# A change to a kernel

A Trainium2 kernel in raw Bass. Each change is traced through the code before it is run; then its result is given, and at the end why.

## The inputs

From the reference program:

~~~python
kernel_name = 'mk_macaron_d1_jaxref_r8_a52be8'
_drawn_inputs = setup_inputs
def setup_inputs(seed: int=0):
    np.random.seed(seed)
    _w = jnp.asarray
    def _L0_attn_setup():
        import jax, jax.numpy as jnp
        import numpy as np
        E = 256
        H = 3
        key = jax.random.key(seed)
        ks = jax.random.split(key, 6)
        B, N = (4, 256)
        x = jax.random.normal(ks[0], (B, N, E), dtype=jnp.float32)
        Wq = jax.random.normal(ks[1], (H, E, E), dtype=jnp.float32) * 0.02
        Wk = jax.random.normal(ks[2], (H, E, E), dtype=jnp.float32) * 0.02
        Wv = jax.random.normal(ks[3], (H, E, E), dtype=jnp.float32) * 0.02
        fc_w = jax.random.normal(ks[4], (E, E), dtype=jnp.float32) * 0.02
        fc_b = jax.random.normal(ks[5], (E,), dtype=jnp.float32) * 0.02
        return {'x': x, 'Wq': Wq, 'Wk': Wk, 'Wv': Wv, 'fc_w': fc_w, 'fc_b': fc_b}
    _L0_attn_in = _L0_attn_setup()
    def _L0_ffn_setup():
        import jax, jax.numpy as jnp
        import numpy as np
        B, S, H = (1, 128, 256)
        F = 128
        E = 16
        K = 2
        NS = 1
        ROUTE_SCALE = 1.0
        key = jax.random.key(seed)
        ks = jax.random.split(key, 8)
        def w(k, shape, fan_in):
            return jax.random.normal(k, shape, jnp.float32) * fan_in ** (-0.5)
        return {'hidden_states': jax.random.normal(ks[0], (B, S, H), jnp.float32), 'gate_w': w(ks[1], (H, E), H), 'expert_bias': jnp.zeros((E,), jnp.float32), 'shared_gate_w': w(ks[2], (H, F * NS), H), 'shared_up_w': w(ks[3], (H, F * NS), H), 'shared_down_w': w(ks[4], (F * NS, H), F * NS), 'experts_gate_up': w(ks[5], (E, H, 2 * F), H), 'experts_down': w(ks[6], (E, F, H), F)}
    _L0_ffn_in = _L0_ffn_setup()
    _d = {'L0_attn_x': _L0_attn_in['x'], 'L0_attn_Wq': _L0_attn_in['Wq'], 'L0_attn_Wk': _L0_attn_in['Wk'], 'L0_attn_Wv': _L0_attn_in['Wv'], 'L0_attn_fc_w': _L0_attn_in['fc_w'], 'L0_attn_fc_b': _L0_attn_in['fc_b'], 'L0_ffn_gate_w': _L0_ffn_in['gate_w'], 'L0_ffn_expert_bias': _L0_ffn_in['expert_bias'], 'L0_ffn_shared_gate_w': _L0_ffn_in['shared_gate_w'], 'L0_ffn_shared_up_w': _L0_ffn_in['shared_up_w'], 'L0_ffn_shared_down_w': _L0_ffn_in['shared_down_w'], 'L0_ffn_experts_gate_up': _L0_ffn_in['experts_gate_up'], 'L0_ffn_experts_down': _L0_ffn_in['experts_down']}
    _x0 = _d['L0_attn_x']
    _d['L0_attn_x'] = jax.random.normal(jax.random.fold_in(jax.random.key(seed), 1), (4, 512, 256), dtype=_x0.dtype)
    del _x0
    return _d
def setup_inputs(seed=0):
    import zlib
    import numpy as np
    out = dict(_drawn_inputs(seed))
    spreads = {'L0_ffn_expert_bias': (0.0, 0.1)}
    factors = {'L0_attn_Wq': 8.0,
     'L0_attn_Wk': 8.0,
     'L0_attn_Wv': 6.719,
     'L0_attn_fc_w': 7.094,
     'L0_attn_fc_b': 4.942}
    for name, (base, spread) in spreads.items():
        noise = np.random.default_rng([zlib.crc32(name.encode()), seed]).standard_normal(out[name].shape)
        drawn = base * np.exp(spread * noise) if base else spread * noise
        out[name] = jnp.asarray(drawn.astype(out[name].dtype))
    for name, factor in factors.items():
        out[name] = (out[name] * factor).astype(out[name].dtype)
    return out
~~~

## The kernel

This version passes the check below. Parts that the changes do not touch are left out, as marked.

~~~python
from contextlib import ExitStack
import numpy as np
import concourse.bass as bass
from concourse import mybir
F32 = mybir.dt.float32
F32R = mybir.dt.float32r
F16 = mybir.dt.float16
I32 = mybir.dt.int32
U32 = mybir.dt.uint32
ALU = mybir.AluOpType
ACT = mybir.ActivationFunctionType
AX = mybir.AxisListType.X
P = 128
BANK = 512
def tiles_per_word(experts):
    return 24 // (experts.bit_length() - 1)
def run(generator):
    for _ in generator:
        pass
def macaron(nc, x_in, w_pack, wq, wk, wv, fc_t, fc_b, gate, bias, pack, out):
    B, N, H = x_in.shape
    T = B * N
    NT = T // P
    TB = N // P
    KH = H // P
    NW = w_pack.shape[0]
    E = NW - 1
    F = P
    HEADS = wq.shape[0]
    TOPK = 2
# ... lines 31 to 37 stand in the diff
    LATE_SPLITS = {1: 14, 3: 15, 5: 16}
    LAST_SPLIT = 13
    FIRST_ROWS = 3
    ROUND = 1.5 * float(P << 23)
    SLOT_TILES = T * TOPK // P + E - 1
    EPS = 1e-5
    WCOLS = KH * 2 * F + H
    GU = 2 * F
    PER_LOAD = 4
    AT_LOADS = -(-SLOT_TILES // PER_LOAD)
    IN_SLAB = "a place in a slab: the expert is at most E - 1 and a rank at most the tokens of all batches"
    BOUNDED = "tile_expert is a count of is_le over E ends, held at E - 1 by a min"
    Q_SCALE = 1.0 / float(np.sqrt(H))
    H_LAG, LAG = 3, 4
    STAGES = 6
    ROWS = 4
    Y_BUFS = PAIRS
    FOLD_STEPS = (12, 24, 36)
    FOLD_LOADS = {8: 1, 16: 2, 28: 3, 40: 4}
    LAST_FOLD_UNIT = 1
    FOLD_PLACE = (0, 1, 0, 1, 0, 0)
    NI = SLOT_TILES
    LATE_T = (B - 1) * TB
    FULL_TILES = (LATE_T * TOPK * P - E * (P - 1)) // P + 1
    EARLY_TILES = LATE_T * TOPK + E - 1
    TILES = (NI, NI)
    BASE = (0, NI)
    DONE = (NI, NI + NI)
    STEPS = (NI + LAG, NI + LAG)
    ROW = H + 16
    SLAB = T + P
    TABLE = ((0, 12, 12), (24, 64, 40))
    SLAB_NORM = {(2, 12 + 2 * i): i for i in range(TB)}
    SLAB_NORM.update({(3, 2 * i): TB + i for i in range(TB)})
    SLAB_NORM.update({(3, (13, 14, 16, 18)[i]): 2 * TB + i for i in range(TB)})
    IN_TURN = ((0, 0), (1, 0), (0, 1), (1, 1), (2, 0), (3, 0), (2, 1), (3, 1))
    SLAB_STORE = {(2, 14 + n): [IN_TURN[n]] for n in range(2 * TB)}
    SLAB_STORE.update({(3, 2 + n): [(TB + IN_TURN[n][0], IN_TURN[n][1])] for n in range(2 * TB)})
    for n in range(2 * TB):
        SLAB_STORE.setdefault((3, (15, 16, 17, 18, 18, 19, 20, 21)[n]), []).append((2 * TB + IN_TURN[n][0], IN_TURN[n][1]))
    ZEROS_AT = (3, 3)
    order = [E] + list(range(E))
    PAIR = 2 * P
    BATCH_PAIRS = N // PAIR
    FRONT_PAIRS = B * BATCH_PAIRS
    units = [(b, h, m) for b in range(B) for h in range(HEADS) for m in range(TB)]
    U = len(units)
    PER_BATCH = HEADS * TB
    BACK_AT = (B - 1) * PER_BATCH + 5
    folds = [(is_v, head) for is_v in (False, True) for head in range(HEADS)]
    pairs_of = [(t, k) for t in range(NT) for k in range(TOPK)]
    def row_value(n):
        return 16 * (n // ROWS + 1)
    y_out_value = [16 * (j // Y_BUFS + 1) for j in range(NI)]
    y_stored = [16 * len(range(i, NI, Y_BUFS)) for i in range(Y_BUFS)]
    pair_value = [16 * (n // PAIRS + 1) for n in range(NT * TOPK)]
    pairs_read = [16 * len(range(i, NT * TOPK, PAIRS)) for i in range(PAIRS)]
    y_put_value = [pairs_read[j % PAIRS] + 16 * (j // PAIRS + 1) for j in range(NI)]
    def put_by(j):
        return [pairs_read[i] + 16 * len(range(i, j, PAIRS)) for i in range(PAIRS)]
    def splits_by(n, on_dve):
        on = sum(i in DVE_SPLITS for i in range(n + 1))
        return on if on_dve else n + 1 - on
    def stage_turn(n):
        return sum(PLACE[i] == PLACE[n] for i in LOADED[:LOADED.index(n) + 1])
    x_rows = x_in.rearrange("b (t p) h -> (b t) p h", p=P)
    out_rows = out.rearrange("b (t p) h -> (b t) p h", p=P)
    xn_dram = nc.dram_tensor("xn_dram", (T, H), F32, kind="Internal").ap()
    y_dram = nc.dram_tensor("y_dram", (NI * P, H), F32, kind="Internal").ap()
    slab_dram = nc.dram_tensor("slab_dram", (E * SLAB + P, ROW), F32, kind="Internal").ap()
    pair_dram = nc.dram_tensor("pair_dram", ((TOPK * NT + NI) * P, H), F32, kind="Internal").ap()
    pair_rows = pair_dram[0:TOPK * T].rearrange("(k t p) h -> t p k h", k=TOPK, p=P)
    xT_dram = nc.dram_tensor("xT_dram", (B - 1, P, KH, N), F32, kind="Internal").ap()
    pe, act, dve, pool, sp = nc.tensor, nc.scalar, nc.vector, nc.gpsimd, nc.sync
    with ExitStack() as ctx:
# ... lines 113 to 144 left out
        before = sbuf("before", [P, P], F16)
# ... lines 146 to 184 left out
        bank = [ctx.enter_context(nc.psum_tensor(f"bank{i}", [P, BANK], F32)) for i in range(8)]
# ... lines 186 to 271 left out
        s_zeroed, s_const, s_small, s_fcb = sem("s_zeroed"), sem("s_const"), sem("s_small"), sem("s_fcb")
# ... lines 273 to 286 left out
        s_logit, s_sigmoid, s_score_t, s_biased = sem("s_logit"), sem("s_sigmoid"), sem("s_score_t"), sem("s_biased")
# ... lines 288 to 326 left out
        def side_pieces(u, b, attn_side, ffn_side):
            if b + 1 < B:
                next(attn_side[b + 1], None)
            else:
                next(ffn_side[b], None)
        def side_pieces_late(u, b, ffn_side):
            if b > 0:
                next(ffn_side[b], None)
        def pe_program():
            bank7_attn = bank7_prev = bank7_score = bank7_base = 0
            def three_pass(dst, lhs, rhs, first=True, last=True):
                n = len(lhs)
                for k in range(n):
                    for i, (l, r) in enumerate(((0, 0), (0, 1), (1, 0))):
                        m = pe.matmul(dst, lhs[k][l], rhs[k][r], start=(first and k == 0 and i == 0),
                                      stop=(last and k == n - 1 and i == 2), skip_group_check=True)
                return m
            def turn(dst, src):
                for k in range(KH):
                    m = pe.transpose(dst[:, k * P:(k + 1) * P], src[:, k * P:(k + 1) * P], ident[:])
                return m
            def wait_bank7():
                if bank7_attn:
                    pe.wait_ge(s_attn_lo, bank7_attn)
                if bank7_prev:
                    pe.wait_ge(s_prev_copy, bank7_prev)
                if bank7_score:
                    pe.wait_ge(s_neg_exp, bank7_score)
                if bank7_base:
                    pe.wait_ge(s_addr, bank7_base)
            def prev_turn(t):
                nonlocal bank7_prev
                pe.wait_ge(s_xn_prev, t + 1)
                wait_bank7()
                bank7_prev = t + 1
                turn(bank[SIDE_BANK], xn_late[t % 2]).then_inc(s_prev_t, 1)
            def prev_router(t):
                pe.wait_ge(s_prev_copy, t + 1)
                wait_bank7()
                for k in range(KH):
                    m = pe.matmul(logits_all[:, t * E:(t + 1) * E], xt32[t % 2][:, k, :], gate_raw[:, k, :],
                                  start=(k == 0), stop=(k == KH - 1), skip_group_check=True)
                m.then_inc(s_prev_router, 1)
            def prev_front(b):
                nonlocal bank7_score
                for q in range(TB + 2):
                    if q >= 2:
                        prev_router(b * TB + q - 2)
                    if 1 <= q <= TB:
                        prev_turn(b * TB + q - 1)
                    if q == TB + 1:
                        bank7_score = b + 1
                    yield
            def front_turn(n):
                dst = bank[n % 2]
                pe.wait_ge(s_row_norm, 2 * n + 2)
                if n >= 2:
                    pe.wait_ge(s_pair_lo, n - 1)
                for q in range(2):
                    for k in range(KH):
                        m = pe.transpose(dst[:, k * PAIR + q * P:k * PAIR + (q + 1) * P],
                                         xn_all[:, 2 * n + q, k * P:(k + 1) * P], ident[:])
                m.then_inc(s_pair_t, 1)
            def late_turn(half):
                dst = bank[LATE_T_BANKS[half]]
                pe.wait_ge(s_row_norm, NT + 2 * half + 2)
                if half == 0:
                    pe.wait_ge(s_g_lo, 2 * B * HEADS)
                else:
                    pe.wait_ge(s_mix_add, NT)
                for q in range(2):
                    for k in range(KH):
                        m = pe.transpose(dst[:, k * PAIR + q * P:k * PAIR + (q + 1) * P],
                                         late_rows[:, 2 * half + q, k * P:(k + 1) * P], ident[:])
                m.then_inc(s_pair_t, 1)
            def front_router(r, b):
                x = front_x[r][b]
                pe.wait_ge(s_pair_lo, (b + 1) * BATCH_PAIRS if r == 0 else FRONT_PAIRS + BATCH_PAIRS)
                if r == 0 and b == 0:
                    pe.wait_ge(s_gate_lo, 1)
                if r == 0 and b >= 2:
                    pe.wait_ge(s_sigmoid, b - 1)
                three_pass(logits_t(r, b), [[gate_sp[:, part, k, :] for part in range(2)] for k in range(KH)],
                           [[x[:, part, k, :] for part in range(2)] for k in range(KH)]).then_inc(s_logit, 1)
            def turn_scores(r, b):
                n = b if r == 0 else B
                pe.wait_ge(s_sigmoid, n + 1)
                if r == 0 and b == B - 1:
                    pe.wait_ge(s_biased, 1)
                for t in range(b * TB, (b + 1) * TB):
                    dst = logits_all[:, t * E:(t + 1) * E] if r == 0 else late_logits[:, t % TB * E:(t % TB + 1) * E]
                    m = pe.transpose(dst, late_score(r, b)[:, t % TB * P:(t % TB + 1) * P],
                                     ident[0:E, 0:E])
                m.then_inc(s_score_t, 1)
            def shared_gu(r, b):
                c = r * B + b
                x = front_x[r][b]
                if r == 0:
                    pe.wait_ge(s_pair_lo, (b + 1) * BATCH_PAIRS)
                elif b < B - 1:
                    pe.wait_ge(s_back_lo, b + 1)
                else:
                    pe.wait_ge(s_pair_lo, FRONT_PAIRS + BATCH_PAIRS)
                if c == 0:
                    pe.wait_ge(s_wlo_dve, 1)
                if r == 0 and b >= EARLY_SHARED:
                    pe.wait_ge(s_hT_lo, DONE[r])
                    pe.wait_ge(s_y_copy, DONE[r])
                    pe.wait_ge(s_act, DONE[r])
                elif r == 1 and b == 0:
                    pe.wait_ge(s_mix_add, LATE_T)
                elif r == 1 and b == 1:
                    pe.wait_ge(s_xt_lo, BASE[1] + FULL_TILES)
                elif r == 1 and b == 2:
                    pe.wait_ge(s_act, BASE[1] + FULL_TILES)
                elif r == 1:
                    pe.wait_ge(s_xt_lo, DONE[1])
                for half, done in ((0, s_sg), (1, s_su)):
                    if c == B and half == 1:
                        pe.wait_ge(s_mix_add, NT)
                    lhs = [[(w_hi, w_lo)[part][:, E * WCOLS + k * GU + half * F:E * WCOLS + k * GU + (half + 1) * F]
                            for part in range(2)] for k in range(KH)]
                    rhs = [[x[:, part, k, :] for part in range(2)] for k in range(KH)]
                    three_pass(bank[shared_banks(r, b)[half]][:], lhs, rhs).then_inc(done, 1)
            def shared_y(r, b, halves=(0, 1)):
                c = r * B + b
                pe.wait_ge(s_slo, c + 1)
                if r == 0 and b == 0:
                    pe.wait_ge(s_pair_lo, FRONT_PAIRS)
                if r == 0 and b >= EARLY_SHARED:
                    pe.wait_ge(s_xt_lo, DONE[r])
                at = E * WCOLS + KH * GU
                for q in range(2 * halves[0], 2 * halves[-1] + 2):
                    if q % 2 == 0 and r == 0 and b == 2:
                        pe.wait_ge(s_ssink, 2 * c - 1 + q // 2)
                    m = three_pass(bank[shared_y_banks(r, b)[q // 2]][:, q % 2 * H:(q % 2 + 1) * H],
                                   [[shared_turned(r, b)[:, part, q * P:(q + 1) * P] for part in range(2)]],
                                   [[w_hi[:, at:at + H], w_lo[:, at:at + H]]])
                    if q % 2 == 1:
                        m.then_inc(s_sy, 1)
            def rank_tokens(r, late):
                pe.wait_ge(s_choice, 2 if late else 1)
                t0, t1 = (SPLIT_AT, NT) if late else (0, SPLIT_AT)
                m = pe.matmul(rank[:, t0:t1, :], before[:], choice[:, t0:t1, :], start=not late, stop=False,
                              skip_group_check=True)
                if late:
                    pe.matmul(rank[:, NT, :], ones[:], half_tile[:], start=False, stop=False, skip_group_check=True)
                for t in range(t0, t1):
                    m = pe.matmul(rank[:, t + 1:NT + 1, :], ones[:],
                                  choice[:, t, :].unsqueeze(1).to_broadcast([P, NT - t, E]), start=False,
                                  stop=(t == NT - 1), skip_group_check=True)
                m.then_inc(s_rank, 1)
            def rank_again(b):
                nonlocal bank7_base
                pe.wait_ge(s_choice, 3 + b)
                if b < B - 1:
                    wait_bank7()
                    bank7_base = b + 1
                else:
                    pe.wait_ge(s_score, 2)
                dst, t0 = rank_batch(b), b * TB
                pe.matmul(dst[:, 0:TB, :], before[:], choice[:, t0:t0 + TB, :], start=True, stop=False,
                          skip_group_check=True)
                for t in range(TB):
# ... lines 491 to 566 left out
            def ffn(r, between, lo=0, hi=NI):
# ... lines 568 to 583 left out
                for s in range(lo, hi + LAG):
                    d, g, v = s - LAG, s - 1, s - H_LAG
                    if lo <= v < hi:
# ... lines 587 to 593 left out
                        if r == 1 and v == 0:
                            pe.wait_ge(s_pair_lo, FRONT_PAIRS + BATCH_PAIRS)
# ... lines 596 to 656 left out
                lhs = [[a_sp[:, part, h, k, f * P:(f + 1) * P] for part in range(2)] for k in range(KH)]
                rhs = [[xT[:, b % 2, part, k, :] for part in range(2)] for k in range(KH)]
                three_pass(bank[G_BANKS[f]][:], lhs, rhs).then_inc(s_g, 1)
            def attn_scores(u, b, h, i):
                keys = slice(i * P, (i + 1) * P)
                if u >= 2:
                    pe.wait_ge(s_exp, u - 1)
                else:
                    pe.wait_ge(s_first_lo, BATCH_PAIRS)
                for k in range(KH):
                    pe.wait_ge(s_g_lo, 2 * (b * HEADS + h) + k + 1)
                    lhs = [[xT[:, b % 2, part, k, keys] for part in range(2)]]
                    rhs = [[g_sp[:, part, k, :] for part in range(2)]]
                    m = three_pass(bank[S_BANKS[u % 2]][:], lhs, rhs, first=(k == 0), last=(k == KH - 1))
                m.then_inc(s_s, 1)
            def attn_values(u, b, h, m):
                keys = slice(m * P, (m + 1) * P)
                if u > 0:
                    pe.wait_ge(s_v_lo, u)
                else:
                    pe.wait_ge(s_ssink, 2 * B)
                pe.wait_ge(s_fold_lo, HEADS + h + 1)
                lhs = [[xT[:, b % 2, part, k, keys] for part in range(2)] for k in range(KH)]
                rhs = [[b_sp[:, part, h, k, :] for part in range(2)] for k in range(KH)]
                three_pass(bank[V_BANK][:, 0:H], lhs, rhs).then_inc(s_v, 1)
            def mix(w):
                b, h, m = units[w]
                i = w % 2
                first, last = (h == 0 and m == 0), (h == HEADS - 1 and m == TB - 1)
                pe.wait_ge(s_e_lo, w + 1)
                pe.wait_ge(s_v_lo, w + 1)
                if w == 0:
                    pe.wait_ge(s_ssink, 2 * (B - 1))
                elif first:
                    pe.wait_ge(s_mix_add, b * TB)
                for q in range(TB):
                    lhs = [[e_sp[:, i, part, q * P:(q + 1) * P] for part in range(2)]]
                    rhs = [[v_sp[:, i, part, :] for part in range(2)]]
                    mm = three_pass(o_tile(q), lhs, rhs, first=(first and q % 2 == 0), last=last)
                    if w == U - 1 and q == 1:
                        mm.then_inc(s_o_last, 1)
                mm.then_inc(s_o, 1)
            def previous_front(b):
                for _ in range(3 if b < B - 1 else 4):
                    yield
                yield from prev_front(b - 1)
                for _ in range(2 if b < B - 1 else 3):
                    yield
                rank_again(b - 1)
                yield
                if b == B - 1:
                    for _ in range(4):
                        yield
                    pack_table(False)
                    yield
            def late_front(s):
                if s == 1:
                    late_turn(0)
                    late_turn(1)
                elif s == 2:
                    front_router(1, B - 1)
                elif s == 3:
                    turn_scores(1, B - 1)
                    shared_y(1, 0)
                    rank_again(B - 1)
                elif s == 6:
                    pack_table(True)
                elif s == 9:
                    shared_gu(1, 1)
                elif s == 10:
                    shared_gu(1, 2)
            pe.wait_ge(s_const, 1)
            front_turn(0)
# ... lines 730 to 741 stand in the diff
            shared_gu(0, 0)
            shared_gu(0, 1)
            pack_experts(0)
            index_tokens(0)
            shared_y(0, 0)
            folded = iter(range(len(folds)))
            def between1(s):
                if s == 1:
                    shared_y(0, 1)
                if s in FOLD_STEPS:
                    fold(next(folded))
            ffn(0, between1)
            shared_gu(0, 2)
            shared_gu(0, 3)
            fold(next(folded))
            shared_y(0, 2)
            shared_y(0, 3)
            first_turn(0)
            fold(next(folded))
            first_g(0, 0)
            first_turn(1)
            first_g(1, 0)
            first_g(0, 1)
            first_g(1, 1)
            attn_side = [None] + [attn_front(b) for b in range(1, B)]
            ffn_side = [None] + [previous_front(b) for b in range(1, B)]
            for u, b, h, m, early, late, nxt in attention_units():
                if early is not None:
                    mix(early)
                if nxt:
                    for f in range(KH):
                        make_g(nxt[0], nxt[1], f)
                if u == 0:
                    attn_values(u, b, h, m)
                attn_scores(u, b, h, m)
                if late is not None:
                    mix(late)
                side_pieces(u, b, attn_side, ffn_side)
                if u > 0:
                    attn_values(u, b, h, m)
                if u == LAST_FOLD_UNIT:
                    fold(next(folded))
                side_pieces_late(u, b, ffn_side)
            run(ffn_side[B - 1])
            for w in MIXED_LATER:
                mix(w)
            shared_gu(1, 0)
            ffn(1, late_front, 0, FULL_TILES)
            def open_late(s):
                if s == FULL_TILES:
                    shared_y(1, 2, (1,))
            shared_y(1, 1)
            shared_y(1, 2, (0,))
            ffn(1, open_late, FULL_TILES)
            shared_gu(1, 3)
            shared_y(1, 3)
        def act_program():
            act.dma_start(gate_raw[:], gate.rearrange("(k p) e -> p k e", p=P)).then_inc(s_small, 16)
            act.dma_start(bias_sb[:], bias).then_inc(s_small, 16)
            def split_weight(n):
                cols = slice(order[n] * WCOLS, (order[n] + 1) * WCOLS)
                act.wait_ge(s_stage[PLACE[n]], 16 * stage_turn(n))
                act.copy(w_hi[:, cols], stages[PLACE[n]]).then_inc(s_whi, 1)
            def prev_front(b):
                for q in range(TB + 2):
                    if 1 <= q <= TB:
                        t = b * TB + q - 1
                        act.wait_ge(s_prev_t, t + 1)
                        if t >= 2:
                            act.wait_ge(s_prev_router, t - 1)
                            act.wait_ge(s_xT[t % 2], 16 * (t // 2))
                        act.copy(xt32[t % 2], bank[SIDE_BANK][:, 0:KH * P].rearrange(
                            "p (k n) -> p k n", k=KH)).then_inc(s_prev_copy, 1)
# ... lines 815 to 827 left out
            def front_hi(r, n):
                half = n % BATCH_PAIRS
                act.wait_ge(s_pair_t, n + 1 if r == 0 else FRONT_PAIRS + half + 1)
                act.copy(front_x[r][n // BATCH_PAIRS][:, 0, :, half * PAIR:(half + 1) * PAIR],
                         bank[n % 2 if r == 0 else LATE_T_BANKS[half]][:].rearrange("p (k n) -> p k n", k=KH)).then_inc(s_pair_hi, 1)
# ... lines 833 to 914 left out
                        act.copy(ht_rows[:, v % 2, 0], bank[HT_BANK][:, 0:P]).then_inc(s_hT_hi, 1)
                    if s < hi:
                        act.wait_ge(s_xt, base + s + 1)
                        if s >= 3:
                            act.wait_ge(s_gu, base + s - 2)
                        elif r == 1:
                            act.wait_ge(s_o, U if s == 2 else U - 1)
                        act.copy(xt_ring[:, s % 3, 0], bank[XT_BANKS[s % 2]][:, 0:KH * P].rearrange(
                            "p (k n) -> p k n", k=KH)).then_inc(s_xt_hi, 1)
                    mid(s)
                    if lo <= g < hi:
                        act.wait_ge(s_gu, base + g + 1)
                        if g >= 2:
                            act.wait_ge(s_hT, base + g - 1)
                        elif r == 0:
                            act.wait_ge(s_slo, EARLY_SHARED)
                        else:
                            act.wait_ge(s_prev_t, LATE_T)
                        act.activation(h_buf[:, g % 2, :], bank[GU_BANKS[g % 2]][:, 0:F], ACT.Silu).then_inc(s_silu, 1)
                    if d >= lo:
                        act.wait_ge(s_y, base + d + 1)
                        if r == 0 and d in (0, 3):
                            act.wait_ge(s_wlo_dve, splits_by(14 + d // 3, True))
                        if d >= Y_BUFS:
                            if r == 0:
                                act.wait_ge(s_y_out[d % Y_BUFS], y_out_value[d - Y_BUFS])
                            else:
                                act.wait_ge(s_pair[d % Y_BUFS], y_put_value[d - Y_BUFS])
                        elif r == 1:
                            act.wait_ge(s_e_lo, U)
                        act.copy(y_buf[r][:, d % Y_BUFS, :], bank[Y_BANKS[d % 2]][:, 0:H]).then_inc(s_y_copy, 1)
                    between(s)
            def split_g_hi(b, h, f):
                n = (b * HEADS + h) * 2 + f
                act.wait_ge(s_g, n + 1)
                if n >= 2 and f == 0:
                    act.wait_ge(s_s, TB * (b * HEADS + h))
                act.copy(g_sp[:, 0, f, :], bank[g_bank(b, h, f)][:]).then_inc(s_g_hi, 1)
            def previous_front(b):
                for _ in range(3 if b < B - 1 else 4):
                    yield
                yield from prev_front(b - 1)
            def table_of(function, n):
                act.wait_ge(s_warm, n)
                act.activation(row_sum[:, 0], minus_half[:, 0:1], function).then_inc(s_warm, 1)
            def late_front(s):
                if s == 0:
                    shared_silu(1, 0)
                elif s == 1:
                    front_hi(1, FRONT_PAIRS - 2)
                    front_hi(1, FRONT_PAIRS - 1)
                elif s == 4:
                    back_hi(1)
                elif s == 5:
                    back_hi(2)
                elif s == 9:
                    shared_silu(1, 1)
                elif s == 10:
                    shared_silu(1, 2)
            def late_score_front(s):
                if s == 2:
                    shared_hi(1, 0)
                    table_of(ACT.Sigmoid, 3)
                    front_sigmoid(1, B - 1)
                    table_of(ACT.Silu, 4)
                    keep_score(1)
            act.wait_ge(s_zeroed, 1)
            act.activation(score[:, 0, 0:1], minus_half[:, 0:1], ACT.Sigmoid).then_inc(s_warm, 1)
            act.wait_ge(s_small, 32)
            act.copy(gate_sp[:, 0], gate_raw[:]).then_inc(s_gate_hi, 1)
            split_weight(0)
            split_weight(1)
            front_norm(0)
# ... lines 988 to 1002 stand in the diff
            front_hi(0, 7)
            split_weight(4)
            front_sigmoid(0, 2)
            split_weight(5)
            front_sigmoid(0, 3)
            split_weight(6)
            split_weight(7)
            keep_score(0)
            shared_silu(0, 0)
            for n in LOADED[8:11]:
                split_weight(n)
            shared_silu(0, 1)
            shared_hi(0, 0)
            split_weight(LOADED[11])
            for n in LOADED[12:]:
                split_weight(n)
            shared_hi(0, 1)
            folded = iter(range(len(folds)))
            def between1(s):
                if s - 1 in FOLD_STEPS:
                    fold_split(next(folded))
            ffn(0, between1)
            shared_silu(0, 2)
            shared_silu(0, 3)
            shared_hi(0, 2)
            fold_split(next(folded))
            shared_hi(0, 3)
            act.wait_ge(s_inv, 1)
            act.activation(row_sum[:, 0], minus_half[:, 0:1], ACT.Exp).then_inc(s_warm, 1)
            first_hi(0)
            fold_split(next(folded))
            first_hi(1)
            def split_e(u):
                i = u % 2
                act.wait_ge(s_exp, u + 1)
                if u >= 2:
                    act.wait_ge(s_o, u - 1)
                else:
                    act.wait_ge(s_y, NI)
                    act.wait_ge(s_fold, len(folds) - 1)
                act.copy(e_sp[:, i, 0, :], e32[:, i, :]).then_inc(s_e_hi, 1)
            attn_side = [None] + [attn_front(b) for b in range(1, B)]
            ffn_side = [None] + [previous_front(b) for b in range(1, B)]
            for f in range(KH):
                split_g_hi(0, 0, f)
            for u, b, h, m, early, late, nxt in attention_units():
                i = u % 2
                if nxt:
                    split_g_hi(nxt[0], nxt[1], 0)
                    split_g_hi(nxt[0], nxt[1], 1)
                side_pieces(u, b, attn_side, ffn_side)
                if u == BACK_AT:
                    back_hi(0)
                act.wait_ge(s_max, u + 1)
                if u >= 2:
                    act.wait_ge(s_e_lo, u - 1)
                    act.wait_ge(s_inv_sum, u - 1)
                else:
                    act.wait_ge(s_first_t, BATCH_PAIRS)
                if u == 0:
                    act.wait_ge(s_warm, 2)
                act.activation(e32[:, i, :], bank[S_BANKS[i]][:], ACT.Exp, bias=row_max[:, i, :],
                               accum_out=row_sum[:, i, :]).then_inc(s_exp, 1)
                if u > 0:
                    split_e(u)
                act.wait_ge(s_v, u + 1)
                act.wait_ge(s_inv_sum, u + 1)
                if u == 0:
                    act.wait_ge(s_sy, 2 * B)
                act.mul(v_sp[:, i, 0, :], bank[V_BANK][:, 0:H], row_inv[:, i, :]).then_inc(s_v_hi, 1)
                if u == 0:
                    split_e(u)
                if u == LAST_FOLD_UNIT:
                    fold_split(next(folded))
                side_pieces_late(u, b, ffn_side)
            run(ffn_side[B - 1])
# ... lines 1079 to 1089 left out
        def dve_program():
# ... lines 1091 to 1096 left out
            def split_weight(n):
                cols = slice(order[n] * WCOLS, (order[n] + 1) * WCOLS)
                dve.wait_ge(s_whi, LOADED.index(n) + 1)
                dve.tensor_tensor(w_lo[:, cols], stages[PLACE[n]], w_hi[:, cols].bitcast(F32),
                                  ALU.subtract).then_inc(s_wlo_dve, 1)
# ... lines 1102 to 1140 left out
            def front_lo(r, n):
                half = n % BATCH_PAIRS
                x = front_x[r][n // BATCH_PAIRS][:, :, :, half * PAIR:(half + 1) * PAIR]
                dve.wait_ge(s_pair_hi, n + 1 if r == 0 else FRONT_PAIRS + half + 1)
                dve.tensor_tensor(x[:, 1], bank[n % 2 if r == 0 else LATE_T_BANKS[half]][:].rearrange("p (k n) -> p k n", k=KH), x[:, 0].bitcast(F32),
                                  ALU.subtract).then_inc(s_pair_lo, 1)
# ... lines 1147 to 1168 left out
            def choose(r, t0, t1):
# ... lines 1170 to 1331 left out
            def pick_tiles(r):
                shape = [P, NT, TOPK, SLOT_TILES + 1]
                if r == 0:
                    dve.wait_ge(s_xn_out, 16 * B)
                    dve.wait_ge(s_pair_t, FRONT_PAIRS)
                else:
                    dve.wait_ge(s_pair_t, 2 * FRONT_PAIRS - BATCH_PAIRS)
# ... lines 1339 to 1525 left out
            def previous_front(b):
# ... lines 1527 to 1530 left out
                    chained(dve.memset(list_first[:, LISTED:], 2.0 * E * SLAB))
                yield
                yield from prev_front(b - 1)
                if b == B - 1:
                    yield
                yield from choose(1, (b - 1) * TB, b * TB)
                if b == B - 1:
                    yield
                    yield
                yield from slab_rows(b - 1)
                if b == B - 1:
                    yield from tile_table(False)
                    rest = list_rest()
                    next(rest)
                    yield
                    write_table(False)
                    next(rest)
                    yield
                    next(rest)
                    yield
            def back_lo(b):
                x = front_x[1][b]
                dve.wait_ge(s_back_hi, b + 1)
                dve.tensor_tensor(x[:, 1], x[:, 1].bitcast(F32), x[:, 0].bitcast(F32), ALU.subtract).then_inc(s_back_lo, 1)
            def late_front():
                dve.wait_ge(s_rstd[2], B)
                dve.wait_ge(s_g, 2 * B * HEADS)
                for t in range(LATE_T, NT):
                    norm_rows(late_rows[:, t - LATE_T, 0:H], t).then_inc(s_row_norm, 1)
                shared_mul(1, 0)
                yield
                front_lo(1, FRONT_PAIRS - 2)
                front_lo(1, FRONT_PAIRS - 1)
                yield
                run(slab_rows(B - 1))
                yield
                shared_sink(1, 0)
                yield
                yield from tile_table(True)
                write_table(True)
                yield
                back_lo(1)
                yield
                back_lo(2)
                while True:
                    yield
            def late_score_front(s):
                if s == 2:
                    shared_lo(1, 0)
                    run(choose(1, LATE_T, NT))
            def late_shared(s):
                if s == 9:
                    run(routing_weights(1, 0, LATE_T))
                elif s == 10:
                    shared_mul(1, 1)
                    run(routing_weights(1, LATE_T, NT))
                elif s == 11:
                    shared_mul(1, 2)
                elif s == 12:
                    shared_lo(1, 1)
            dve.wait_ge(s_const, 1)
            chained(dve.tensor_scalar(slab_at[:], expert_no[:], float(SLAB), None, ALU.mult))
            chained(dve.tensor_copy(slab_to[:], slab_at[:]))
            chained(dve.tensor_scalar(tile_at[:], tile_at[:], float(P), ROUND, ALU.mult, ALU.add))
            chained(dve.tensor_copy(expert_nos[0], expert_no[:]))
            chained(dve.tensor_copy(lane_nos[0], lane_no16[:]))
            chained(dve.tensor_copy(unrounds[0], unround[:]))
            front_stats(0)
            split_weight(0)
            front_stats(1)
            dve.wait_ge(s_gate_hi, 1)
            dve.tensor_tensor(gate_sp[:, 1], gate_raw[:], gate_sp[:, 0].bitcast(F32), ALU.subtract).then_inc(s_gate_lo, 1)
            split_weight(1)
# ... lines 1604 to 1617 stand in the diff
            pick_lanes(0, 0)
            count_experts(0)
            pick_lanes(0, 1)
            shared_mul(0, 0)
            pick_lanes(0, 2)
            experts(0)
            scale_tokens(0)
            pick_lanes(0, 3)
            shared_mul(0, 1)
            shared_lo(0, 0)
            indexed(0)
            run(routing_weights(0, 0, NT))
            shared_sink(0, 0)
            shared_lo(0, 1)
            folded = iter(range(len(folds)))
            def between1(s):
                if s == 1:
                    shared_sink(0, 1)
                if s in LATE_SPLITS:
                    split_weight(LATE_SPLITS[s])
                if s - 1 in FOLD_STEPS:
                    fold_split(next(folded))
            ffn(0, between1)
            shared_mul(0, 2)
            shared_mul(0, 3)
            first_front()
            attn_side = [None] + [attn_front(b) for b in range(1, B)]
            ffn_side = [None] + [previous_front(b) for b in range(1, B)]
            for f in range(KH):
                split_g_lo(0, 0, f)
            fold_split(HEADS + 1)
            for u, b, h, m, early, late, nxt in attention_units():
                i = u % 2
                if early is not None:
                    attn_out(early)
                dve.wait_ge(s_s, u + 1)
                dve.tensor_reduce(row_max[:, i, :], bank[S_BANKS[i]][:], AX, ALU.max, negate=True).then_inc(s_max, 1)
                if nxt:
                    split_g_lo(nxt[0], nxt[1], 0)
                    split_g_lo(nxt[0], nxt[1], 1)
                if b + 1 < B:
                    side_pieces(u, b, attn_side, ffn_side)
                if late is not None:
                    attn_out(late)
                if b + 1 == B:
                    side_pieces(u, b, attn_side, ffn_side)
                slab_side(u, b, 0)
                dve.wait_ge(s_exp, u + 1)
                dve.reciprocal(row_inv[:, i, :], row_sum[:, i, :]).then_inc(s_inv_sum, 1)
                dve.wait_ge(s_v_hi, u + 1)
                dve.scalar_tensor_tensor(out=v_sp[:, i, 1, :], in0=bank[V_BANK][:, 0:H], scalar=row_inv[:, i, :],
                                         in1=v_sp[:, i, 0, :].bitcast(F32), op0=ALU.mult,
                                         op1=ALU.subtract).then_inc(s_v_lo, 1)
                if u == LAST_FOLD_UNIT:
                    fold_split(len(folds) - 1)
                side_pieces_late(u, b, ffn_side)
                slab_side(u, b, 1)
            run(ffn_side[B - 1])
            for w in MIXED_LATER:
                attn_out(w)
            measure(B - 1)
            late_side = late_front()
            def between2(s):
                next(late_side)
                late_shared(s)
            ffn(1, between2, 0, FULL_TILES, late_score_front)
            shared_lo(1, 2)
            shared_sink(1, 1)
            def open_late(s):
                if s == FULL_TILES:
                    shared_sink(1, 2, (0,))
            def open_mid(s):
                if s == FULL_TILES + 1:
# ... lines 1691 to 1703 left out
        def pool_program():
# ... lines 1705 to 1727 left out
            def split_weight(n):
                cols = slice(order[n] * WCOLS, (order[n] + 1) * WCOLS)
                pool.wait_ge(s_whi, LOADED.index(n) + 1)
                pool.tensor_tensor(w_lo[:, cols], stages[PLACE[n]], w_hi[:, cols].bitcast(F32),
                                   ALU.subtract).then_inc(s_wlo_pool, 1)
# ... lines 1733 to 1843 left out
            def ffn():
                for n in range(NI):
                    if n == FIRST_ROWS:
                        split_weight(LAST_SPLIT)
# ... lines 1848 to 1856 left out
            for n in range(NW):
                if n not in DVE_SPLITS and n != LAST_SPLIT:
                    split_weight(n)
# ... lines 1860 to 1874 left out
            run(ffn_side[B - 1])
# ... lines 1876 to 1884 left out
        def sp_program():
# ... lines 1886 to 2026 left out
            run(ffn_side[B - 1])
# ... lines 2028 to 2040 left out
            run(tail2())
# ... lines 2042 to 2079 left out
~~~

## The check

Each version is built for the chip and then run in the instruction-level simulator with its race detector on. The run must end, and the outputs must be finite and agree with the reference within bounds. A version can fail by a data race, a semaphore race, a deadlock, NaN or inf, wrong values, a read of memory that it has not written, or a refusal by the build. The simulator fills memory that was never written with NaN and refuses most reads of bytes that still belong to an earlier tile.

## Change 1, to the kernel above

~~~diff
--- before.py
+++ after.py
@@ -31,7 +31,7 @@
     PAIRS = 6
     CHUNK = 8
     EARLY_SHARED = 2
-    SPLIT_AT = 12
+    SPLIT_AT = 8
     DVE_SPLITS = (0, 1, 2, 14, 15, 16)
     LOADED = (0, 1, 2, 3, 4, 5, 6, 7, 8, 9, 10, 11, 14, 15, 12, 13, 16)
     PLACE = (0, 1, 2, 3, 4, 5, 0, 1, 2, 3, 4, 5, 2, 3, 0, 1, 5)
@@ -730,12 +730,12 @@
             front_turn(1)
             for b in range(1, B):
                 front_turn(2 * b)
+                front_turn(2 * b + 1)
                 front_router(0, b - 1)
-                front_turn(2 * b + 1)
                 if b > 1:
                     turn_scores(0, b - 2)
+            front_router(0, B - 1)
             turn_scores(0, B - 2)
-            front_router(0, B - 1)
             turn_scores(0, B - 1)
             rank_tokens(0, False)
             rank_tokens(0, True)
@@ -988,15 +988,15 @@
             front_norm(1)
             front_hi(0, 0)
             front_hi(0, 1)
-            split_weight(2)
             front_norm(2)
             front_hi(0, 2)
             front_hi(0, 3)
+            split_weight(2)
             front_norm(3)
+            front_hi(0, 4)
+            front_hi(0, 5)
             act.wait_ge(s_warm, 1)
             front_sigmoid(0, 0)
-            front_hi(0, 4)
-            front_hi(0, 5)
             split_weight(3)
             front_sigmoid(0, 1)
             front_hi(0, 6)
@@ -1604,14 +1604,12 @@
             front_stats(2)
             front_lo(0, 0)
             front_stats(3)
-            front_lo(0, 1)
+            for n in range(1, 4):
+                front_lo(0, n)
             split_weight(2)
-            for n in range(2, FRONT_PAIRS - 1):
+            for n in range(4, FRONT_PAIRS):
                 front_lo(0, n)
-            first_choice = choose(0, 0, SPLIT_AT)
-            next(first_choice)
-            front_lo(0, FRONT_PAIRS - 1)
-            run(first_choice)
+            run(choose(0, 0, SPLIT_AT))
             run(choose(0, SPLIT_AT, NT))
             slots(0)
             pick_tiles(0)
~~~

### Trace

1. The diff, hunk by hunk:
   - `SPLIT_AT` goes from 12 to 8, which alters the ranges of `choose` and `rank_tokens`.
   - PE: `front_turn(2b+1)` moves ahead of `front_router(0, b-1)`, and `front_router(0, 3)` ahead of `turn_scores(0, 2)`. This touches banks 0 and 1, `logits_t`, `logits_all`, `s_pair_t`, `s_logit`, `s_score_t`.
   - ACT: `split_weight(2)` moves after `front_hi(0, 3)`; `front_hi(0, 4)` and `(0, 5)` move before `front_sigmoid(0, 0)`.
   - DVE: `front_lo` 1 to 3 precede `split_weight(2)`, and all eight precede `choose(0, 0, 8)`, which now runs whole.

2. Sizes: B=4, TB=4, NT=16, E=16, FRONT_PAIRS=8. The PE order becomes turns 0, 1, 2, 3, router 0, turns 4, 5, router 1, scores 0, turns 6, 7, router 2, scores 1, router 3, scores 2, scores 3.

3. Can the turns deadlock? Turn 2 waits `s_pair_lo` 1, turn 3 waits 2, and router 0 waits 2. Turn 4 waits 3, from `front_lo(0, 2)`, which needs `front_hi(0, 2)` and turn 2, all earlier. Turn 5 waits 4, and router 1 also waits 4. DVE reaches `front_lo(0, 3)` before its weight split, so these counts arrive.

4. Last trips: turn 6 waits `s_pair_lo` 5 and sits behind scores 0, which need `s_sigmoid` 1. ACT issues `front_hi` 4 and 5, then sigmoid 0. Those copies need turns 4 and 5, and neither turn waits for a sigmoid. Turn 7 waits 6. Router 2 waits `s_pair_lo` 6 and `s_sigmoid` 1. Router 3 waits 8 and 2. Sigmoid 1 precedes `front_hi(0, 6)`, so no cycle appears.

5. Does the moved weight split wait on itself? DVE `split_weight(2)` waits `s_whi` 3. ACT produces that after `front_hi(0, 3)`, which needs turn 3 and hence `front_lo(0, 1)`. That instruction precedes the DVE split. The ACT order of weights 0, 1, 2, 3 is unchanged, so `s_whi` counts keep their meaning.

6. Are banks 0 and 1 reused safely? Turn n waits `s_pair_lo >= n - 1`, which is completion of `front_lo(0, n-2)`. That instruction waited for the matching `front_hi`. Both readers are finished, including for turn 3 in its new place.

7. Does the new split break the rank sum? The early pass writes `rank[:, 0:8, :]` with start true, then for t=0 writes tiles 1 to 16, and for t=7 tiles 8 to 16. The late pass uses start false on 8 to 15 and runs t=8 to 15. At t=15 only `rank[:, 16, :]` is written, one tile wide, matching `NT - t` = 1. Total columns are 17 × 16 = 272, within a bank. The bits set by the early pass make the late pass add; every prefix remains covered.

8. What protects score reads by the first `choose`? Its body is left out. The visible handshake is in `turn_scores`: `if r == 0 and b == B - 1: pe.wait_ge(s_biased, 1)`. With the old split, the first choice covered tiles 0 to 11, batches 0 to 2, and scores 3 were exactly the next PE write to `logits_all`. The literal `B - 1` therefore matches 12 // 4 = 3.

9. With the new split, the first choice covers tiles 0 to 7, batches 0 and 1. Their scores are complete at `s_score_t` 2. The next PE write is `turn_scores(0, 2)`, into `logits_all[:, 128:192]`; it waits only `s_sigmoid` 3, an ACT count. It has no wait on `s_biased`. The biased read of columns 0 to 127 by DVE is then unordered with that transpose.

10. Do disjoint columns save it? `logits_all` has 16 × 16 = 256 fp32 columns, 1 KiB. The Trainium skill's PSUM page states that two engines on one bank and quadrant at once collide even at different addresses. All 128 partitions are transposed into, so every quadrant is shared.

11. Does another wait order them? Router 3 waits `s_pair_lo` 8, which DVE raises just before starting `choose`. It puts the start of the choice near PE's router 3 and scores 2, without making PE wait for the read. Sigmoid 3 comes from ACT after router 2 and does not depend on the choice. On PE, only scores 3 wait for `s_biased`. Whether the omitted `choose` waits for `t1 // TB` scores or a fixed three is not printed. A fixed three would cover this read.

12. The turns, weight splits and rank accumulation hold. The unshifted guard against a shifted split is the weak place: a PSUM bank conflict between the DVE score read and `turn_scores(0, 2)` is the forecast, subject to the unseen wait value.

Verdict before the run: it fails with a data race (chance of passing: 27 in 100).

### Result

The version failed with a data race.

~~~text
PsumBankConflict: PSUM bank conflict (core 0): PE WRITE(bank7) and the earlier DVE READ(bank7) both use PSUM bank 7, partitions 0-31, and nothing orders them: the earlier instruction is DVE instruction #51 and engine PE is only synchronized with DVE instructions through #50.
Prior Instruction I-10230 : DVE TensorTensor wait:S[s_small]>=32 out=[dt.float32@route_set+256:[[1792, 128], [1, 128]]] in=[dt.float32@bank7_set+256:[[512, 128], [1, 128]], dt.float32@bias_sb_set:[[16, 128], [0, 8], [1, 16]]] op=AluOpType.add  update:S[s_biased]++1
Current Instruction I-3870 :  PE Matmult wait:S[s_sigmoid]>=3 out=[dt.float32@bank7_set+384:[[512, 128], [1, 16]]] in=[dt.float32@ident_set:[[128, 16], [1, 16]], dt.float32@route_set+1024:[[1792, 16], [1, 128]]] start_tensor_calc=True stop_tensor_calc=True is_transpose=True tile_size=(32, 128) tile_position=(0, 0) 
~~~

## Trying a fix

Step 9 found this fault: the DVE add reads bank 7 columns 256 to 383, batches 0 and 1, and the PE transpose waiting `s_sigmoid` 3 writes from 384. The `s_biased` wait must move from batch 3 to batch `SPLIT_AT // TB`, which is 2.

~~~diff
--- before.py
+++ after.py
@@ -412,5 +412,5 @@
                 n = b if r == 0 else B
                 pe.wait_ge(s_sigmoid, n + 1)
-                if r == 0 and b == B - 1:
+                if r == 0 and b == SPLIT_AT // TB:
                     pe.wait_ge(s_biased, 1)
                 for t in range(b * TB, (b + 1) * TB):
~~~

Scores 2 now wait for the reported add, and scores 3 follow on PE. The add can arrive: all eight turns and scores 1 precede the new wait, and the report shows that the read did not wait for scores 2. The second choice likely waits for four scores. The remaining risk is in its left-out body, where eight tiles instead of four could meet a buffer or count still fitted to the old split. Chance of passing: 77 in 100.

The patched version passed the check.

The run confirms that the patched version passes the whole check, in the simulator only, as it was not run on a chip. The patch cures the fault: PE waits for the first biased add before scores 2, and scores 3 follow in queue order. It takes away only the overlap of scores 2 with that add, and that overlap is the fault itself. The forecast's four-score wait and its buffer risk are guesses at the left-out `choose`.

## Why change 1 failed

The message reports a PE write and a DVE read of bank 7, partitions 0-31, that nothing orders. The deciding rule is in the Trainium skill's PSUM page: two engines that access one bank and quadrant at the same time collide even at different columns, with wrong reads and an error status. Before the change, the wait for `s_biased` stood before the first score transpose that follows the first choice. On a chip the read can return wrong data, with that error, if the two overlap in time (not run).

The trace in hindsight. The forecast was right, by the true cause. Steps 8 to 10 decided it, and they hold.

Step 11 left open the wait inside the left-out `choose`. The result settles that it does not cover scores 2, since the add is unordered with that transpose. The pass of the patched version supports, in the simulator, what the trace concluded on turns, weight splits and rank accumulation.

To carry over. When a constant that splits work into passes moves, find each guard that encodes the old split as a literal, and check the first write by another engine after the new split against the reader of the same PSUM bank and quadrant, even where the columns are disjoint.
